# A change to a kernel

A Trainium2 kernel in raw Bass. Each change is traced through the code before it is run; then its result is given, and at the end why.

## The inputs

From the reference program:

~~~python
kernel_name = 'mk_xattn_seq_d1_seqx_r2_80a393'
~~~

The reference program's inputs, by name, type and shape:

~~~text
x: float32 [16, 512, 512]
ctx_1024: float32 [16, 512, 512]
L0_xattn_Wq: float32 [512, 512]
L0_xattn_bq: float32 [512]
L0_xattn_Wk: float32 [512, 512]
L0_xattn_bk: float32 [512]
L0_xattn_Wv: float32 [512, 512]
L0_xattn_bv: float32 [512]
L0_xattn_Wo: float32 [512, 512]
L0_xattn_bo: float32 [512]
L0_xattn_ln1_g: float32 [512]
L0_xattn_ln1_b: float32 [512]
L0_xattn_W1: float32 [512, 2048]
L0_xattn_b1: float32 [2048]
L0_xattn_W2: float32 [2048, 512]
L0_xattn_b2: float32 [512]
L0_xattn_ln2_g: float32 [512]
L0_xattn_ln2_b: float32 [512]
~~~

## The kernel

This version passes the check below. Parts that the changes do not touch are left out, as marked.

~~~python
import numpy as np
import concourse.bass as bass
from concourse import mybir
from contextlib import ExitStack
F32 = mybir.dt.float32
F32R = mybir.dt.float32r
BF16 = mybir.dt.bfloat16
U32 = mybir.dt.uint32
F16 = mybir.dt.float16
ALU = mybir.AluOpType
ACT = mybir.ActivationFunctionType
AX_X = mybir.AxisListType.X
P = 128
# ... lines 14 to 20 left out
class Item:
    def __init__(self, n, parity):
        self.n, self.parity = n, parity
def due(window, slot, slots, items, first, span=1):
    n, parity = window
    for back in range(BACK + 1):
        k = slot + slots * back - first
        if 0 <= k < span:
            at = n - back if back else n
            if not isinstance(at, int) or 0 <= at < items:
                yield Item(at, (parity - back) % 2), k
def after_first(steps):
    return [(item, k) for item, k in steps if not (isinstance(item.n, int) and item.n == 0)]
def wait_for(eng, sem, per, item, c):
    if isinstance(item.n, int):
        if per * item.n + c > 0:
            eng.wait_ge(sem, per * item.n + c)
    else:
        eng.wait_ge(sem, item.n * per + c if c else item.n * per)
def wait_for_all(eng, *waits):
    values = []
    for sem, per, item, c in waits:
        if isinstance(item.n, int):
            values.append(per * item.n + c)
        else:
            values.append(eng.snap(eng.to_reg(item.n * per + c)))
    for (sem, _, item, _), value in zip(waits, values):
        if not isinstance(item.n, int) or value > 0:
            eng.wait_ge(sem, value)
def run_windows(eng, items, emit, peeled=BACK):
    for w in range(peeled):
        emit((w, w % 2))
    with eng.Fori(0, (items - peeled) // 2) as pair:
        for parity in range(2):
            emit((pair * 2 + (peeled + parity), parity))
# ... lines 56 to 91 stand in the diff
    GROUPS = HEADS // 4
    HD = D // HEADS
    QT = S // P
    VW = 3 * HD + 2
    SLOTS = 12 * GROUPS
# ... lines 97 to 103 stand in the diff
    LIN = 32
    OUT = LIN + 4
    MAX_AT = LIN + 25
    ROW_AT = MAX_AT + 11
    ST_AT = ROW_AT + 6
    PV_AT = ST_AT + 3
    UNITS = [("v", 0), ("v", 1), ("k", 0), ("q", 0), ("v", 2), ("k", 1), ("q", 1), ("v", 3),
             ("k", 2), ("q", 2), ("k", 3), ("q", 3)]
# ... lines 112 to 120 stand in the diff
    ST_UNITS = [((0, 0),), ((1, 0), (3, 3 * P)), ((2, 0),)]
    ST_WIDTH = [4 * P, 4 * P, 2 * P]
    FIRST = [("v", None), ("c", None), ("k", LIN + 1), ("q", LIN + 5)]
    NCHUNK = 2 * KT
    CONSTS = 5 + 6 + 3 + 2
    RAW = KT
    PROBS = 4
    with ExitStack() as stack:
        def sb(name, shape, dt):
            return stack.enter_context(nc.sbuf_tensor(name, shape, dt))
        def sem(name):
            return stack.enter_context(nc.semaphore(name))
        with ExitStack() as place:
            place.enter_context(nc.sbuf_tensor("first_at", [P, 4, KT, S], F32))
            first = place.enter_context(nc.sbuf_tensor("first", [P, len(FIRST), KT, S], F32))
        acts = {"c": sb("ctxT", [P, 2, KT, S], F32R), "x": sb("xT", [P, 2, KT, S], F32R)}
        stage = sb("stage", [P, 2, 2, 2, S], F32R)
        probs = sb("probs", [P, PROBS, S], F32)
        prob_hi = sb("prob_hi", [P, 4, S], F16)
        prob_lo = sb("prob_lo", [P, 4, S], F16)
        W = {w: sb(f"w{w}", [P, 2, KT, D], F32R) for w in "vkq"}
        heads = sb("heads", [P, GROUPS, 2, 4, S], F32R)
        raw = sb("raw", [P, RAW, D], F32)
# ... lines 144 to 147 left out
        rows = sb("rows", [P, 2, 32], F32)
        osum = sb("osum", [P, QT, HD], F32)
        onorm = sb("onorm", [P, 2, QT, 4, HD], F32)
        bias = {"k": sb("bk", [P, GROUPS], F32), "q": sb("bq", [P, GROUPS], F32)}
# ... lines 152 to 156 left out
        lin_ps = stack.enter_context(nc.psum_tensor("lin_ps", [P, 2, 512], F32))
        max_ps = stack.enter_context(nc.psum_tensor("max_ps", [P, 2, 512], F32))
        st_ps = stack.enter_context(nc.psum_tensor("st_ps", [P, 2, 512], F32))
# ... lines 160 to 164 left out
        raw_loaded = [sem(f"raw_loaded{i}") for i in range(RAW)]
        hi_done = sem("hi_done")
        lo_done = sem("lo_done")
# ... lines 168 to 186 left out
        def chunk_of(kind, j):
            return {"c": 3 * KT, "x": 4 * KT}[kind] + j
# ... lines 189 to 193 left out
        block = stack.enter_context(nc.Block())
        @block.sync
        def _(sp):
            sources = {"v": weights["v"], "c": cT[0], "k": weights["k"], "q": weights["q"]}
            for g, (kind, _) in enumerate(FIRST):
# ... lines 199 to 204 left out
                if kind == "k":
                    sp.wait_ge(consts, 1)
                    sp.dma_start(ctx_rows.rearrange("(b s) d -> b s d", s=S)[:, 0, :],
# ... lines 208 to 213 stand in the diff
                return a[bass.ds(sp.snap(item.n), 1), j * P:(j + 1) * P, :].rearrange("a p s -> (a p) s")
            def emit(window):
                for s in range(SLOTS):
                    if isinstance(window[0], int) and (window[0], s) == (B + 1, EARLY):
                        sp.wait_ge(lin_step, SLOTS * B)
# ... lines 219 to 242 stand in the diff
                                         (st_done, SLOTS, item, 12 * t + 12 - SLOTS))
                            for part in range(3):
                                for i in range(4):
                                    four = stage[32 * i:32 * i + 32, t % 2, :, :, :].rearrange("p a b n -> p (a b) n")
                                    pick = (four[:, 0:3:2, :], four[:, 1:3, :], four[:, 0:4:3, :])[part]
# ... lines 248 to 256 stand in the diff
                            wait_for_all(sp, (lo_done, NCHUNK, item, chunk_of("c", j) + 1))
                            sp.dma_start(raw[:, j, :], src).then_inc(raw_loaded[j], 16)
                    for t in range(GROUPS):
                        for item, _ in due(window, s, SLOTS, B, PV_AT + 12 * t + 14):
                            f = t * P
                            if isinstance(item.n, int):
# ... lines 263 to 266 left out
                            src = onorm[:, t % 2, :, :, :].rearrange("p q h d -> p q (h d)")
                            wait_for_all(sp, (o_out, HEADS, item, 4 * t + 4))
                            sp.dma_start(dst[1:P, 0, :], src[1:P, 0, :]).then_inc(stored[t % 2], 16)
                            sp.dma_start(dst[:, 1:QT, :], src[:, 1:QT, :]).then_inc(stored[t % 2], 16)
                    for t in range(GROUPS):
                        for item, _ in due(window, s, SLOTS, B, ROW_AT + 12 * t):
                            wait_for_all(sp, (rows_ready, GROUPS, item, t + 1))
                            both = heads[96:98, t, 0, :, :].bitcast(F32).rearrange("p h (q a n) -> p (h q) a n",
                                                                                   a=P // 32, n=32)
# ... lines 276 to 285 stand in the diff
            zeros = vf[:, 0:P // 2].bitcast(BF16)
            pool.memset(onorm[0:B, 0, :, :, :].rearrange("p q h d -> p (q h d)"), 0.0).then_inc(consts, 1)
            pool.memset(vf[:, 0:P // 2], 0.0).then_inc(consts, 1)
# ... lines 289 to 308 left out
            def emit(window):
                for s in range(SLOTS):
                    for item, k in due(window, s, SLOTS, B, ST_AT, SLOTS):
# ... lines 312 to 314 left out
                        pool.tensor_tensor(prob_lo[:, k % 4, 0:w], probs[:, k % PROBS, 0:w],
                                           prob_hi[:, k % 4, 0:w], ALU.subtract).then_inc(pl_done, 1)
            run_windows(pool, B, emit)
# ... lines 318 to 324 stand in the diff
                act.activation(parts[:, 0, :], src, ACT.Copy).then_inc(hi_done, 1)
            for kind, at in FIRST:
                if at is None:
                    first_split(kind, split_first)
            act.wait_ge(const_loaded, 32)
            def emit(window):
                for s in range(SLOTS):
                    for kind, at in FIRST:
                        if isinstance(window[0], int) and (window[0], s) == (0, at):
                            first_split(kind, split_first)
                    for n, (kind, t) in enumerate(UNITS):
                        if kind == "v":
                            for item, _ in due(window, s, SLOTS, B, OUT + 4 * n):
                                wait_for(act, lin_step, SLOTS, item, 4 * n + 4)
                                wait_for(act, pv_done, SLOTS, item, 1 - SLOTS)
                                act.activation(V[:, item.parity, t, :, HD:2 * HD],
                                               lin_ps[:, n % 2, :].rearrange("p (h d) -> p h d", d=HD), ACT.Copy
                                               ).then_inc(v_hi, 1)
                            for item, _ in due(window, s, SLOTS, B, OUT + 4 * n + 1):
                                wait_for(act, lin_out, len(UNITS), item, n + 1)
                                act.activation(V[:, item.parity, t, :, 2 * HD:3 * HD],
# ... lines 346 to 353 left out
                    for j in range(KT):
                        for item, _ in after_first(due(window, s, SLOTS, B, CTX_SPLIT + 2 * j)):
# ... lines 356 to 372 left out
        def _(dve):
            def split(item, kind, j):
                wait_for(dve, hi_done, NCHUNK, item, chunk_of(kind, j) + 1)
                dve.tensor_tensor(acts[kind][:, 1, j, :], raw[:, j, :], acts[kind][:, 0, j, :], ALU.subtract
                                  ).then_inc(lo_done, 1)
            def split_first(n, src, parts):
                dve.wait_ge(hi_done, n + 1)
                dve.tensor_tensor(parts[:, 1, :], src, parts[:, 0, :], ALU.subtract).then_inc(lo_done, 1)
            for kind, at in FIRST:
# ... lines 382 to 401 stand in the diff
                dve.wait_ge(bounds.step, 3)
                dve.scalar_tensor_tensor(out=value[:, 3:4], in0=w1, scalar=evac[:, 0:1], in1=b1,
                                         op0=ALU.mult, op1=ALU.add).then_inc(bounds.step, 1)
# ... lines 405 to 419 left out
                dve.tensor_tensor(evac[:, 0:1], evac[:, 2:3], scale[:, 3:4], ALU.mult).then_inc(bounds.ready, 1)
            def emit(window):
                for s in range(SLOTS):
# ... lines 423 to 441 stand in the diff
                            wait_for(dve, max_read, NMAX * GROUPS, item, NMAX * (t + 1))
                            wait_for(dve, rows_ready, GROUPS, item, t)
                            by_head = maxima[:, t % 2, :, :].rearrange("p q h -> p h q")
# ... lines 445 to 447 left out
                            dve.scalar_tensor_tensor(out=lo.bitcast(F32R), in0=by_head, scalar=-1.0, in1=hi,
                                                     op0=ALU.mult, op1=ALU.subtract).then_inc(neg_step, 1)
                            wait_for(dve, neg_step, 2 * GROUPS, item, 2 * t + 2)
                            wait_for(dve, rows_loaded[t % 2], 128, item, 64 * (t // 2))
                            dve.transpose(rows[:, t % 2, :].bitcast(U32),
                                          negmax_parts[:, :, :, :].rearrange("p c h q -> p (c h q)").bitcast(U32)
                                          ).then_inc(rows_ready, 1)
                    for j in range(KT):
                        for item, _ in after_first(due(window, s, SLOTS, B, CTX_SPLIT + 2 * j + 2)):
# ... lines 457 to 459 left out
                    for n, (kind, t) in enumerate(UNITS):
                        if kind == "v":
                            vr = vf[:, :].rearrange("p (h d) -> p h d", d=HD)
                            for item, _ in due(window, s, SLOTS, B, OUT + 4 * n):
                                wait_for(dve, v_hi, QT, item, t + 1)
                                wait_for(dve, v_lo, QT, item, t)
                                dve.tensor_tensor(vr, lin_ps[:, n % 2, :].rearrange("p (h d) -> p h d", d=HD),
                                                  V[:, item.parity, t, :, HD:2 * HD], ALU.subtract
                                                  ).then_inc(lin_out, 1)
                            for item, _ in due(window, s, SLOTS, B, OUT + 4 * n + 2):
                                wait_for(dve, v_mid, QT, item, t + 1)
                                dve.tensor_tensor(V[:, item.parity, t, :, 0:HD], vr,
                                                  V[:, item.parity, t, :, 2 * HD:3 * HD], ALU.subtract
                                                  ).then_inc(v_lo, 1)
                        else:
                            qk = "qk".index(kind)
                            for item, _ in due(window, s, SLOTS, B, OUT + 4 * n):
                                wait_for(dve, kq_hi, len(KQ_INDEX), item, KQ_INDEX[kind, t] + 1)
                                dve.scalar_tensor_tensor(out=stage[:, t % 2, qk, 1, :], in0=lin_ps[:, n % 2, :],
                                                         scalar=bias[kind][:, t:t + 1], in1=stage[:, t % 2, qk, 0, :],
                                                         op0=ALU.add, op1=ALU.subtract).then_inc(lin_out, 1)
                    for t in range(GROUPS):
                        for item, k in due(window, s, SLOTS, B, MAX_AT + 12 * t, 12):
                            if k < NMAX:
                                q, hs = MAX_UNITS[k]
# ... lines 485 to 496 left out
                                for a, h in enumerate(hs):
                                    last = dve.tensor_tensor_reduce(
                                        out=scores[:, a, :], in0=scores[:, a, :], in1=mask_q[:, S - w:S], scale=1.0,
                                        scalar=MASKED, op0=ALU.add, op1=ALU.max, accum_out=maxima[:, t % 2, q, h:h + 1])
                                last.then_inc(max_read, 1)
                    for h in range(HEADS):
                        t, i = h // 4, h % 4
                        o = o_ps[:, h % 2, 0:QT * VW].rearrange("p (q w) -> p q w", w=VW)
                        for item, _ in due(window, s, SLOTS, B, PV_AT + 3 * h + 3):
                            wait_for(dve, pv_done, SLOTS, item, 3 * h + 3)
                            wait_for(dve, o_out, HEADS, item, h)
                            dve.tensor_reduce(osum[:, :, :],
                                              o[:, :, 0:3 * HD].rearrange("p q (c d) -> p q d c", c=3),
                                              AX_X, ALU.add).then_inc(o_step, 1)
# ... lines 511 to 522 left out
        def _(pe):
            pe.wait_ge(consts, CONSTS)
            def scores_for_max(item, t, k):
                q, hs = MAX_UNITS[k]
# ... lines 527 to 535 left out
                for a, i in enumerate(hs):
                    last = pe.matmul(max_ps[:, bank, a * w:(a + 1) * w], heads[0:96, t, 0, i, q * P:(q + 1) * P],
                                     heads[0:96, t, 1, i, 0:w], start=(q > 0 and a == 0), stop=(a == len(hs) - 1),
                                     skip_group_check=True)
                last.then_inc(max_done, 1)
            def linear(window, s):
                for n, (kind, t) in enumerate(UNITS):
                    a = acts["x" if kind == "q" else "c"]
                    for item, j in due(window, s, SLOTS, B, LIN + 4 * n, 4):
                        first = isinstance(item.n, int) and item.n == 0
                        if n == 0 and first:
                            pe.wait_ge(lo_done, KT + j + 1)
                        elif n in (0, UNITS.index(("q", 0))):
                            wait_for(pe, lo_done, NCHUNK, item, chunk_of("cx"[n > 0], j) + 1)
                        elif first and (kind, t) == ("k", 0) and j == 0:
                            pe.wait_ge(lo_done, 3 * KT)
                        if j == 0:
                            wait_for(pe, lin_out, len(UNITS), item, n - 1)
                        for m, (aw, aa) in enumerate(((0, 0), (0, 1), (1, 0))):
                            if kind == "v":
                                last = pe.matmul(lin_ps[:, n % 2, :], a[:, aw, j, t * P:(t + 1) * P],
                                                 W[kind][:, aa, j, :], start=(j == 0 and m == 0),
                                                 stop=(j == KT - 1 and m == 2))
                            else:
                                last = pe.matmul(lin_ps[:, n % 2, :], W[kind][:, aw, j, t * P:(t + 1) * P],
                                                 a[:, aa, j, :], start=(j == 0 and m == 0),
                                                 stop=(j == KT - 1 and m == 2))
                        last.then_inc(lin_step, 1)
# ... lines 564 to 568 left out
            def transposed_scores(window, s, opens):
                for item, k in due(window, s, SLOTS, B, ST_AT, SLOTS):
# ... lines 571 to 575 left out
                    for m, (kt, at) in enumerate(ST_UNITS[c]):
                        w = S - kt * P
                        last = pe.matmul(st_ps[:, k % 2, at:at + w], heads[0:98, t, 1, i, kt * P:(kt + 1) * P],
                                         heads[0:98, t, 0, i, kt * P:S], start=(opens and m == 0), stop=not opens,
                                         skip_group_check=True)
                    if not opens:
                        last.then_inc(st_done, 1)
            def values(window, s):
                for item, k in due(window, s, SLOTS, B, PV_AT, SLOTS):
# ... lines 585 to 590 left out
                    for m, (kt, at) in enumerate(ST_UNITS[c]):
                        for q in range(kt, QT):
# ... lines 593 to 597 left out
                            last = pe.matmul(o[:, HD:3 * HD + 1], prob_lo[:, k % 4, col:col + P],
                                             v[:, HD:3 * HD + 1], start=False, stop=(c == 2),
                                             skip_group_check=True)
                    last.then_inc(pv_done, 1)
            def masks(window, s, opens):
                for item, k in due(window, s, SLOTS, B, ST_AT, SLOTS):
# ... lines 604 to 607 left out
                    last = pe.matmul(tiles, identb[:, :], mask_k[:, 0:len(unit), :] if k % 3 else mask_k0[:, :, :],
                                     start=opens, stop=not opens, skip_group_check=True)
                    if not opens:
                        last.then_inc(st_done, 1)
# ... lines 612 to 629 left out
class Early:
    def __init__(self, nc, stack, d, ff):
        self.RAW, self.U, self.bytes = 4, 2, 0
        with ExitStack() as place:
            def sb(name, shape):
                self.bytes += 4 * int(np.prod(shape[1:]))
                return place.enter_context(nc.sbuf_tensor(name, shape, F32))
            self.raw = sb("raw2", [P, self.RAW, d])
            self.o_in = sb("o_in", [P, self.U, d])
            self.x_in = sb("x_in", [P, self.U, d])
            self.vec = {v: sb("vec_" + v, [P, d]) for v in FRONT_VECTORS + BACK_VECTORS}
            self.b1c = sb("b1c", [P, ff // P])
            self.bvc = sb("bvc", [P, d // P])
        self.stored = [stack.enter_context(nc.semaphore(f"stored{i}")) for i in range(2)]
        self.raw_loaded = [stack.enter_context(nc.semaphore(f"w_loaded{i}")) for i in range(self.RAW)]
        self.o_loaded = [stack.enter_context(nc.semaphore(f"o_loaded{u}")) for u in range(self.U)]
        self.x_loaded = stack.enter_context(nc.semaphore("x_loaded"))
        self.front_loaded = stack.enter_context(nc.semaphore("front_loaded"))
        self.back_loaded = stack.enter_context(nc.semaphore("back_loaded"))
    def load_blocks(self, sp, u, rows, loaded):
        for b in range(P // 32):
            src = rows.rearrange("(a t) (j b f) -> b t j a f", t=32, f=32, b=P // 32)[b]
            dst = self.o_in[32 * b:32 * b + 32, u, :].rearrange("t (j a f) -> t j a f", f=32, a=P // 32)
            sp.dma_start(dst, src).then_inc(loaded[u], 16)
# ... lines 654 to 657 left out
    def load(self, sp, ctx_rows, x, wo, b1, bv, vectors):
        T = self.U * P
        self.load_tokens(sp, ctx_rows[0:T, :], x[0:T, :])
        for n in range(self.RAW):
            sp.dma_start(self.raw[:, n, :], wo[n * P:(n + 1) * P, :]).then_inc(self.raw_loaded[n], 16)
        for names, loaded in ((FRONT_VECTORS, self.front_loaded), (BACK_VECTORS, self.back_loaded)):
            for v in names:
                sp.dma_start(self.vec[v][:, :], vectors[v].rearrange("(a n) -> a n", a=1).to_broadcast([P, x.shape[1]])
                             ).then_inc(loaded, 16)
        sp.dma_start(self.b1c[:, :], b1).then_inc(self.front_loaded, 16)
        sp.dma_start(self.bvc[:, :], bv).then_inc(self.front_loaded, 16)
def feed(nc, ctx_rows, all_stored, x, wo, w1, w2, early, out, bounds):
    N, D = x.shape
    FF = w1.shape[1]
    KT, FT = D // P, FF // P
    U = early.U
    T = U * P
    CHUNKS = N // T
    SLOTS = FT
    assert early.RAW == KT
    assert D == 512 and FT == 16 and N % T == 0 and CHUNKS % 2 == 0 and CHUNKS > BACK
    LOAD = 0
    ADD_BO = 2
    OTR = 2
    PROJ = 5
    RES = 7
# ... lines 684 to 695 stand in the diff
        def sem(name):
            return stack.enter_context(nc.semaphore(name))
        sb("early", [P, early.bytes], mybir.dt.uint8)
        raw, o_in, x_in, vec, b1c, bvc = early.raw, early.o_in, early.x_in, early.vec, early.b1c, early.bvc
        raw_loaded, o_loaded, x_loaded = early.raw_loaded, early.o_loaded, early.x_loaded
        front_loaded, back_loaded = early.front_loaded, early.back_loaded
        x1_rows = nc.dram_tensor("x1_rows", [T, D], F32, kind="Internal").ap()
        Wo = sb("Wo", [P, 2, KT, D], F32R)
        W1 = sb("W1", [P, 2, KT, FF], F16)
        W2 = sb("W2", [P, 2, FT, D], F16)
        turned = sb("turned", [P, 2, 2, KT, T], F32R)
        x1_halves = sb("x1_halves", [P, 2, 2, KT, T], F16)
# ... lines 708 to 715 stand in the diff
        mv = sb("mv", [P, 2, U, 2], F32)
        gate = sb("gate", [P, 2, 1], F32)
        sd = sb("sd", [P, 2, U], F32)
        ve = sb("ve", [P, 2, U], F32)
        rs = sb("rs", [P, 2, 3, U], F32)
        acc = stack.enter_context(nc.psum_tensor("acc", [P, 2, U, 512], F32))
        h_ps = stack.enter_context(nc.psum_tensor("h_ps", [P, 2, 512], F32))
        front = stack.enter_context(nc.psum_tensor("front", [P, 2, 512], F32))
# ... lines 724 to 748 left out
        h_lo = sem("h_lo")
        ffn_done = sem("ffn_done")
# ... lines 751 to 777 left out
        def _(sp):
# ... lines 779 to 784 left out
            def emit(window):
                for s in range(SLOTS):
# ... lines 787 to 798 left out
                    for n in weights_due(window, s):
                        if n + RAW < len(chunks):
                            sp.wait_ge(w_lo, n + 1)
                            sp.dma_start(raw[:, n % RAW, :], chunks[n + RAW][0]).then_inc(raw_loaded[n % RAW], 16)
# ... lines 803 to 827 left out
        def _(act):
# ... lines 829 to 831 left out
            def emit(window):
                for s in range(SLOTS):
                    for kind, at in ((0, OTR), (1, X1_TURN)):
                        for u in range(U):
                            for item, _ in due(window, s, SLOTS, CHUNKS, at + (1 + 2 * u, u)[kind]):
                                n = U * kind + u
                                both = turned[:, item.parity, :, :, u * P:(u + 1) * P]
                                if kind:
                                    wait_for(act, x1_turned, U, item, u + 1)
                                    wait_for(act, h_done, FT, item, -FT)
                                    act.activation(x1_halves[:, item.parity, 0, :, u * P:(u + 1) * P],
# ... lines 843 to 845 left out
                                else:
                                    wait_for(act, ctx_turned, U, item, u + 1)
                                    wait_for(act, proj_done, U, item, -U)
                                    if isinstance(item.n, int) and item.n == 1:
                                        act.wait_ge(bv_done, 1)
                                act.activation(both[:, 0, :, :], block_turned[:, :, :], ACT.Copy).then_inc(turned_hi, 1)
                    if isinstance(window[0], int) and (window[0], s) == (0, OTR + 1):
                        act.wait_ge(front_loaded, 16 * (len(FRONT_VECTORS) + 2))
                        act.activation(bv_parts[:, 0, :, :], bvc[:, :].unsqueeze(2).to_broadcast([P, KT, P]), ACT.Copy
                                       ).then_inc(bv_hi, 1)
                    for n in weights_due(window, s):
                        act.wait_ge(raw_loaded[n % RAW], 16 * (n // RAW + 1))
                        if n < KT:
                            act.activation(chunks[n][1][:, 0, :], raw[:, n % RAW, :], ACT.Copy).then_inc(w_hi, 1)
                        else:
                            act.activation(chunks[n][1][:, 0, :], raw[:, n % RAW, :], ACT.Copy, scale=weight_scale[n]
# ... lines 862 to 864 left out
                    for item, _ in due(window, s, SLOTS, CHUNKS, RES2 + 1):
                        root(1, item)
                    for item, f in due(window, s, SLOTS, CHUNKS, FFN1, FT):
# ... lines 868 to 878 stand in the diff
        @block.vector
        def _(dve):
            def statistics(norm, item, u, tile):
                dve.bn_stats(stats[:, norm, u, :], tile).then_inc(ln_step[norm], 1)
            def variance(norm, item, tiles):
# ... lines 884 to 889 left out
                for u, tile in enumerate(tiles):
                    dve.scalar_tensor_tensor(out=tile, in0=tile, scalar=mv[:, norm, u, 0:1],
                                             in1=vec[f"g{norm + 1}"][:, :], op0=ALU.subtract, op1=ALU.mult
                                             ).then_inc(ln_scaled[norm], 1)
            def normalise(norm, item, tiles):
# ... lines 895 to 906 left out
                for u, tile in enumerate(tiles):
# ... lines 908 to 916 left out
            def emit(window):
                for s in range(SLOTS):
# ... lines 919 to 934 left out
                    for kind, at in ((0, OTR), (1, X1_TURN)):
                        for u in range(U):
                            for item, _ in due(window, s, SLOTS, CHUNKS, at + (1 + 2 * u, u)[kind]):
                                n = U * kind + u
                                wait_for(dve, turned_hi, 2 * U, item, n + 1)
                                if kind:
                                    both = x1_halves[:, item.parity, :, :, u * P:(u + 1) * P]
                                    dve.scalar_tensor_tensor(out=both[:, 1, :, :], in0=block_turned[:, :, :],
                                                             scalar=scale_x1, in1=both[:, 0, :, :], op0=ALU.mult,
                                                             op1=ALU.subtract).then_inc(turned_lo, 1)
# ... lines 945 to 948 left out
                    if isinstance(window[0], int) and (window[0], s) == (0, OTR + 1):
                        dve.wait_ge(bv_hi, 1)
                        dve.tensor_tensor(bv_parts[:, 1, :, :], bvc[:, :].unsqueeze(2).to_broadcast([P, KT, P]),
                                          bv_parts[:, 0, :, :], ALU.subtract).then_inc(bv_lo, 1)
                    for n in weights_due(window, s):
# ... lines 954 to 958 left out
                        else:
                            dve.scalar_tensor_tensor(out=dst[:, 1, :], in0=raw[:, n % RAW, :], scalar=weight_scale[n],
                                                     in1=dst[:, 0, :], op0=ALU.mult, op1=ALU.subtract
                                                     ).then_inc(w_lo, 1)
                    for u in range(U):
                        for item, _ in due(window, s, SLOTS, CHUNKS, RES + 2 * u):
# ... lines 965 to 967 left out
                            tile = x1[:, item.parity, u, :]
# ... lines 969 to 971 left out
                            if u == U - 1:
                                variance(0, item, [x1[:, item.parity, v, :] for v in range(U)])
                    for item, _ in due(window, s, SLOTS, CHUNKS, NORM1):
                        normalise(0, item, [x1[:, item.parity, u, :] for u in range(U)])
                    for item, _ in due(window, s, SLOTS, CHUNKS, RES2):
                        if isinstance(item.n, int) and item.n == 0:
                            dve.wait_ge(back_loaded, 16 * len(BACK_VECTORS))
                        for u in range(U):
                            wait_for(dve, ffn_done, FT, item, FT)
                            wait_for(dve, b2_added, U, item, u + 1)
                            wait_for(dve, y_stored, 16, item, 0)
                            dve.scalar_tensor_tensor(out=y[:, u, :], in0=acc[:, item.parity, u, :], scalar=y_evac,
                                                     in1=x1[:, item.parity, u, :], op0=ALU.mult, op1=ALU.add
# ... lines 985 to 987 left out
                        variance(1, item, [y[:, u, :] for u in range(U)])
                    for item, _ in due(window, s, SLOTS, CHUNKS, RES2 + 1):
# ... lines 990 to 996 stand in the diff
        def _(pe):
            def emit(window):
                for s in range(SLOTS):
                    if isinstance(window[0], int) and (window[0], s) == (0, BV_AT):
                        pe.wait_ge(bv_lo, 1)
                        pe.wait_ge(w_lo, KT)
                        for j in range(KT):
                            for m, (aa, aw) in enumerate(((0, 0), (0, 1), (1, 0))):
                                last = pe.matmul(front[:, 1, :], bv_parts[:, aa, j, :], Wo[:, aw, j, :],
                                                 start=(j == 0 and m == 0), stop=(j == KT - 1 and m == 2))
                        last.then_inc(bv_done, 1)
                    for u in range(U):
                        for item, half in due(window, s, SLOTS, CHUNKS, PROJ + 2 * u, 2):
                            if half == 0:
                                wait_for(pe, turned_lo, 2 * U, item, u + 1)
                                wait_for(pe, res_done, U, item, u + 1 - U)
                                if u == 1 and isinstance(item.n, int) and item.n == 0:
                                    pe.wait_ge(bo_step, 3)
                                if isinstance(item.n, int) and item.n == 0:
                                    pe.wait_ge(w_lo, KT)
                            for j in range(half * KT // 2, (half + 1) * KT // 2):
                                for m, (aa, aw) in enumerate(((0, 0), (0, 1), (1, 0))):
                                    last = pe.matmul(front[:, u, :], turned[:, item.parity, aa, j, u * P:(u + 1) * P],
                                                     Wo[:, aw, j, :], start=(j == 0 and m == 0),
                                                     stop=(j == KT - 1 and m == 2))
                            if half:
                                last.then_inc(proj_done, 1)
                    for item, f in due(window, s, SLOTS, CHUNKS, FFN1, FT):
                        if f == 0:
                            wait_for(pe, turned_lo, 2 * U, item, 2 * U)
                        if isinstance(item.n, int) and item.n == 0:
                            pe.wait_ge(w_lo, w1_chunks(f))
                        wait_for(pe, h_out, FT, item, f + 1 - 2)
                        for j in range(KT):
                            for m, (aw, aa) in enumerate(((0, 0), (0, 1), (1, 0))):
                                last = pe.matmul(h_ps[:, f % 2, 0:T], W1[:, aw, j, f * P:(f + 1) * P],
                                                 x1_halves[:, item.parity, aa, j, :], start=(j == 0 and m == 0),
                                                 stop=(j == KT - 1 and m == 2))
                        last.then_inc(h_done, 1)
                    for item, f in due(window, s, SLOTS, CHUNKS, FFN2, FT):
                        if f == 0:
                            wait_for(pe, y_done, U, item, -U)
                        if isinstance(item.n, int) and item.n == 0:
                            pe.wait_ge(w_lo, w2_chunks(f))
# ... lines 1041 to 1059 stand in the diff
                               lambda sp: early.load(sp, ctx_rows, a["x"], a["Wo"], a["b1"], a["bv"], vectors),
                               bounds)
        feed(nc, ctx_rows, all_stored, a["x"], a["Wo"], a["W1"], a["W2"], early, out, bounds)
def kernel(**inputs):
# ... lines 1064 to 1067 left out
    def columns(v):
        return v.reshape(-1, P).T
    x, ctx = given("x"), given("ctx_1024")
    b, s, d = x.shape
    w = {n: given("L0_xattn_" + n) for n in ("Wq", "Wk", "Wv", "Wo", "W1", "W2", "bq", "bk", "bv", "bo", "b1", "b2",
# ... lines 1073 to 1079 stand in the diff
    for name in INPUTS:
        arrays["in_" + name] = np.ascontiguousarray(layout[name])
        args[name] = nc.dram_tensor("in_" + name, arrays["in_" + name].shape, F32, kind="ExternalInput").ap()
    out = nc.dram_tensor("out", [b * s, d], F32, kind="ExternalOutput").ap()
# ... lines 1084 to 1086 left out
~~~

## The check

Each version is built for the chip and then run in the instruction-level simulator with its race detector on. The run must end, and the outputs must be finite and agree with the reference within bounds. A version can fail by a data race, a semaphore race, a deadlock, NaN or inf, wrong values, a read of memory that it has not written, or a refusal by the build. The simulator fills memory that was never written with NaN and refuses most reads of bytes that still belong to an earlier tile.

## Change 1, to the kernel above

~~~diff
--- before.py
+++ after.py
@@ -56,36 +56,34 @@
     for w in range(items, items + BACK):
         emit((w, w % 2))
 class Bounds:
-    def __init__(self, nc, stack, w1, w2, b1, g1, be1, d):
+    def __init__(self, nc, stack, w1, w2, b1, g1, be1):
         def sb(name, shape, dt=F32):
             return stack.enter_context(nc.sbuf_tensor(name, shape, dt))
         def sem(name):
             return stack.enter_context(nc.semaphore(name))
-        self.chunk = sb("scan_chunk", [P, 512])
-        self.part = sb("scan_part", [P, 1])
+        self.large = [w1.rearrange("r (c n) -> (r c) n", n=512), w2.rearrange("r (c n) -> (r c) n", n=512)]
+        b1_cols, norm_cols = b1.shape[1], g1.shape[0] // P
+        self.small_at = [(b1, slice(0, b1_cols))]
+        for n, v in enumerate((g1, be1)):
+            at = b1_cols + n * norm_cols
+            self.small_at.append((v.rearrange("(p n) -> p n", p=P), slice(at, at + norm_cols)))
+        self.b1_part, self.norm_part = slice(0, b1_cols), slice(b1_cols, b1_cols + 2 * norm_cols)
+        self.small = sb("scan_small", [P, b1_cols + 2 * norm_cols])
+        self.part = sb("scan_part", [P, 2])
         self.top = sb("scan_top", [P, 4])
         self.value = sb("scale_value", [P, 4])
         self.power = sb("scale_power", [P, 4])
         self.scale = sb("scale", [P, 4])
         self.evac = sb("scale_evac", [P, 4])
-        self.rows = nc.dram_tensor("scan_rows", [2, P], F32, kind="Internal").ap()
+        self.rows = nc.dram_tensor("scan_rows", [P, 4], F32, kind="Internal").ap()
         self.cleared = sem("scan_cleared")
-        self.loaded = sem("scan_loaded")
+        self.small_loaded = sem("scan_small_loaded")
         self.seen = sem("scan_seen")
         self.kept = sem("scan_kept")
         self.spread = sem("scan_spread")
+        self.gathered = sem("scan_gathered")
         self.step = sem("scale_step")
         self.ready = sem("scales_ready")
-        self.small = [(v[n * 512:(n + 1) * 512].rearrange("(a n) -> a n", a=1).to_broadcast([P, 512]), column)
-                      for v, column in ((b1, 2), (g1, 3), (be1, 3)) for n in range(v.shape[0] // 512)]
-        self.large = [w1.rearrange("r (c n) -> (r c) n", n=512), w2.rearrange("r (c n) -> (r c) n", n=512)]
-    def load(self, sp, src):
-        sp.dma_start(self.chunk[:, :], src).then_inc(self.loaded, 16)
-    def look(self, dve):
-        return dve.tensor_reduce(self.part[:, :], self.chunk[:, :], AX_X, ALU.max, apply_absolute_value=True)
-    def keep(self, dve, column):
-        top = self.top[:, column:column + 1]
-        return dve.tensor_tensor(top, top, self.part[:, :], ALU.max)
 def attention(nc, xT, cT, weights, biases, ctx_rows, stored, load_early, bounds):
     B, D, S = xT.shape
     KT = D // P
@@ -97,7 +95,7 @@
     SCALE = float(HD) ** -0.5
     PROB_BIAS = PROB_BITS * float(np.log(2.0))
     assert D == S == 512 and HD == 32 and B % 2 == 0 and B > BACK
-    CTX_LOAD = 0
+    CTX_LOAD = 8
     CTX_SPLIT = 24
     X_LOAD = 28
     X_SPLIT = 37
@@ -112,9 +110,9 @@
     KQ_INDEX = {u: n for n, u in enumerate(u for u in UNITS if u[0] != "v")}
     GROUP_READY = {t: OUT + 4 * UNITS.index(("q", t)) + 1 for t in range(GROUPS)}
     EARLY = ROW_AT + 12 * (GROUPS - 1) + 1 - 2 * SLOTS
-    SCAN = [(14, 20), (38, 44)]
-    SCANS = len(SCAN)
-    SMALL = len(bounds.small)
+    SCAN_LOAD = 44
+    SCAN_LOOK = SLOTS + 6
+    SCANS = len(bounds.large)
     MAX_UNITS = [(0, (0, 1, 2, 3)), (1, (0, 1)), (1, (2, 3)), (2, (0,)), (2, (1,)), (2, (2,)), (2, (3,)),
                  (3, (0,)), (3, (1,)), (3, (2,)), (3, (3,))]
     NMAX = len(MAX_UNITS)
@@ -208,6 +206,8 @@
                                  onorm[0:B, 0, :, :, :].rearrange("p q h d -> p (q h d)")).then_inc(first_rows, 16)
                     for i in range(KT):
                         sp.dma_start(raw[:, i, :], xT[0, i * P:(i + 1) * P, :]).then_inc(raw_loaded[i], 16)
+            for src, at in bounds.small_at:
+                sp.dma_start(bounds.small[:, at], src).then_inc(bounds.small_loaded, 16)
             def source(a, item, j):
                 if isinstance(item.n, int):
                     return a[item.n, j * P:(j + 1) * P, :]
@@ -219,24 +219,21 @@
                         for i in range(2):
                             sp.wait_ge(stored[i], 32 * GROUPS // 2)
                         load_early(sp)
-                    for n, (at, _) in enumerate(SCAN):
-                        for item, _ in due(window, s, SLOTS, B, at):
+                    for item, _ in due(window, s, SLOTS, B, SCAN_LOAD):
+                        for n in range(SCANS):
                             whole = bounds.large[n]
                             if isinstance(item.n, int):
                                 src = whole[item.n * P:(item.n + 1) * P, :]
                             else:
                                 src = whole[bass.ds(sp.snap(item.n * P), P), :]
-                            wait_for_all(sp, (bounds.seen, SCANS, item, SMALL + n))
-                            bounds.load(sp, src)
-                    if isinstance(window[0], int) and (window[0], s) == (B, 2):
-                        sp.wait_ge(bounds.kept, SMALL + SCANS * B)
-                        for n in range(SCANS):
-                            sp.dma_start(bounds.rows[n:n + 1, :].rearrange("a p -> p a"), bounds.top[:, n:n + 1]
-                                         ).then_inc(bounds.spread, 16)
-                        sp.wait_ge(bounds.spread, 16 * SCANS)
-                        sp.dma_start(bounds.chunk[:, 0:SCANS * P],
-                                     bounds.rows.rearrange("a p -> (a p)").rearrange("(a n) -> a n", a=1)
-                                     .to_broadcast([P, SCANS * P])).then_inc(bounds.loaded, 16)
+                            wait_for_all(sp, (lo_done, NCHUNK, item, chunk_of("x", n) + 1))
+                            sp.dma_start(raw[:, n, :], src).then_inc(raw_loaded[n], 16)
+                    if isinstance(window[0], int) and (window[0], s) == (B, SCAN_LOOK - SLOTS + 2):
+                        sp.wait_ge(bounds.kept, B)
+                        sp.dma_start(bounds.rows, bounds.top[:, :]).then_inc(bounds.spread, 16)
+                        sp.wait_ge(bounds.spread, 16)
+                        sp.dma_start(raw[:, 0, :], bounds.rows.rearrange("p c -> (p c)").rearrange("(a n) -> a n", a=1)
+                                     .to_broadcast([P, 4 * P])).then_inc(bounds.gathered, 16)
                     for t in range(GROUPS):
                         for item, _ in due(window, s, SLOTS, B, GROUP_READY[t]):
                             wait_for_all(sp, (lin_out, len(UNITS), item, UNITS.index(("q", t)) + 1),
@@ -248,9 +245,11 @@
                                     sp.dma_start(heads[32 * part:32 * part + 32, t, :, i, :].bitcast(F32),
                                                  pick.bitcast(F32)).then_inc(heads_loaded[t], 16)
                     for j in range(KT):
-                        for item, _ in after_first(due(window, s, SLOTS, B, CTX_LOAD + 2 * j)):
+                        for item, _ in after_first(due(window, s, SLOTS, B, CTX_LOAD + j)):
                             src = source(cT, item, j)
                             wait_for_all(sp, (lo_done, NCHUNK, item, chunk_of("x", j) + 1 - NCHUNK))
+                            if j < SCANS:
+                                pass
                             sp.dma_start(raw[:, j, :], src).then_inc(raw_loaded[j], 16)
                         for item, _ in after_first(due(window, s, SLOTS, B, X_LOAD + 2 * j)):
                             src = source(xT, item, j)
@@ -276,10 +275,6 @@
                             for a in range(P // 32):
                                 sp.dma_start(both[:, :, a, :], rows[32 * a:32 * a + 32, t % 2, :]
                                              ).then_inc(rows_loaded[t % 2], 16)
-            for n, (src, _) in enumerate(bounds.small):
-                if n:
-                    sp.wait_ge(bounds.seen, n)
-                bounds.load(sp, src)
             run_windows(sp, B, emit)
         @block.gpsimd
         def _(pool):
@@ -318,7 +313,7 @@
         @block.scalar
         def _(act):
             def split(item, kind, j):
-                wait_for(act, raw_loaded[j], 32, item, 16 if kind == "x" else 0)
+                wait_for(act, raw_loaded[j], 48 if j < SCANS else 32, item, 16 if kind == "x" else 0)
                 act.activation(acts[kind][:, 0, j, :], raw[:, j, :], ACT.Copy).then_inc(hi_done, 1)
             def split_first(n, src, parts):
                 act.wait_ge(first_loaded[n], 16)
@@ -382,20 +377,11 @@
                 if at is None:
                     first_split(kind, split_first)
             dve.wait_ge(const_loaded, 32)
-            dve.memset(bounds.top[:, :], 0.0).then_inc(bounds.cleared, 1)
-            for n, (_, column) in enumerate(bounds.small):
-                dve.wait_ge(bounds.loaded, 16 * (n + 1))
-                if n:
-                    dve.wait_ge(bounds.kept, n)
-                else:
-                    dve.wait_ge(bounds.cleared, 1)
-                bounds.look(dve).then_inc(bounds.seen, 1)
-                dve.wait_ge(bounds.seen, n + 1)
-                bounds.keep(dve, column).then_inc(bounds.kept, 1)
+            dve.memset(bounds.top[:, 0:SCANS], 0.0).then_inc(bounds.cleared, 1)
             def scales(dve):
                 w1, w2, b1, norm = (bounds.top[:, n:n + 1] for n in range(4))
                 value, power, scale, evac = bounds.value, bounds.power, bounds.scale, bounds.evac
-                dve.wait_ge(bounds.kept, SMALL + SCANS * B + 1)
+                dve.wait_ge(bounds.kept, B + 1)
                 dve.tensor_scalar(value[:, 0:2], bounds.top[:, 0:2], 1e-12, None, ALU.max).then_inc(bounds.step, 1)
                 dve.tensor_scalar(value[:, 2:3], norm, NORM_BOUND, 1e-12, ALU.mult, ALU.max).then_inc(bounds.step, 1)
                 dve.tensor_scalar(evac[:, 0:1], norm, 2.0 * D, None, ALU.mult).then_inc(bounds.step, 1)
@@ -423,19 +409,26 @@
                     for kind, at in FIRST:
                         if isinstance(window[0], int) and (window[0], s) == (0, at):
                             first_split(kind, split_first)
-                    for n, (_, at) in enumerate(SCAN):
-                        for item, _ in due(window, s, SLOTS, B, at):
-                            wait_for(dve, bounds.loaded, 16 * SCANS, item, 16 * (SMALL + n + 1))
-                            wait_for(dve, bounds.kept, SCANS, item, SMALL + n)
-                            bounds.look(dve).then_inc(bounds.seen, 1)
-                            wait_for(dve, bounds.seen, SCANS, item, SMALL + n + 1)
-                            bounds.keep(dve, n).then_inc(bounds.kept, 1)
-                    if isinstance(window[0], int) and (window[0], s) == (B, 12):
-                        dve.wait_ge(bounds.loaded, 16 * (SMALL + SCANS * B + 1))
-                        dve.tensor_reduce(bounds.top[:, 0:SCANS],
-                                          bounds.chunk[:, 0:SCANS * P].rearrange("p (a n) -> p a n", n=P), AX_X, ALU.max
+                    if isinstance(window[0], int) and (window[0], s) == (0, SLOTS - 1):
+                        dve.wait_ge(bounds.small_loaded, 16 * len(bounds.small_at))
+                        for column, at in ((2, bounds.b1_part), (3, bounds.norm_part)):
+                            dve.tensor_reduce(bounds.top[:, column:column + 1], bounds.small[:, at], AX_X, ALU.max,
+                                              apply_absolute_value=True).then_inc(bounds.cleared, 1)
+                    for item, _ in due(window, s, SLOTS, B, SCAN_LOOK):
+                        for n in range(SCANS):
+                            wait_for(dve, raw_loaded[n], 48, item, 32)
+                        wait_for(dve, bounds.kept, 1, item, 0)
+                        dve.tensor_reduce(bounds.part[:, :], raw[:, 0:SCANS, :], AX_X, ALU.max,
+                                          apply_absolute_value=True).then_inc(bounds.seen, SCANS)
+                        wait_for(dve, bounds.seen, SCANS, item, SCANS)
+                        if isinstance(item.n, int) and item.n == 0:
+                            dve.wait_ge(bounds.cleared, 3)
+                        top = bounds.top[:, 0:SCANS]
+                        dve.tensor_tensor(top, top, bounds.part[:, :], ALU.max).then_inc(bounds.kept, 1)
+                    if isinstance(window[0], int) and (window[0], s) == (B, SCAN_LOOK - SLOTS + 10):
+                        dve.wait_ge(bounds.gathered, 16)
+                        dve.tensor_reduce(bounds.top[:, :], raw[:, 0, :].rearrange("p (r c) -> p c r", c=4), AX_X, ALU.max
                                           ).then_inc(bounds.kept, 1)
-                    if isinstance(window[0], int) and (window[0], s) == (B, 14):
                         scales(dve)
                     for t in range(GROUPS):
                         for item, _ in due(window, s, SLOTS, B, ROW_AT + 12 * t):
@@ -684,12 +677,14 @@
     NORM1 = 10
     X1_TURN = 14
     FFN1 = 16
-    FFN2 = FFN1 + 2
+    FFN2 = FFN1 + 4
     RES2 = FFN2 + FT
     STORE = RES2 + 4
     W1Q = FF // 512
     RAW = early.RAW
     PEELED = 4
+    HS = 8
+    HF = 4
     with ExitStack() as stack:
         def sb(name, shape, dt):
             return stack.enter_context(nc.sbuf_tensor(name, shape, dt))
@@ -708,8 +703,8 @@
         b1s = sb("b1s", [P, FT], F32)
         block_turned = sb("block_turned", [P, KT, P], F32)
         x1 = sb("x1", [P, 2, U, D], F32)
-        hf = sb("hf", [P, 2, T], F32)
-        hs = sb("hs", [P, 4, 2, T], F16)
+        hf = sb("hf", [P, HF, T], F32)
+        hs = sb("hs", [P, HS, 2, T], F16)
         y = sb("y", [P, U, D], F32)
         bo_row0 = sb("bo_row0", [P, D], F32)
         stats = sb("stats", [P, 2, U, 6], F32)
@@ -868,11 +863,11 @@
                         if isinstance(item.n, int) and item.n == 0 and f == 0:
                             act.wait_ge(b1_scaled, 1)
                         wait_for(act, h_done, FT, item, f + 1)
-                        wait_for(act, h_lo, FT, item, f + 1 - 2)
-                        wait_for(act, ffn_done, FT, item, f + 1 - 4)
-                        act.activation(hf[:, f % 2, :], h_ps[:, f % 2, 0:T], ACT.Relu,
+                        wait_for(act, h_lo, FT, item, f + 1 - HF)
+                        wait_for(act, ffn_done, FT, item, f + 1 - HS)
+                        act.activation(hf[:, f % HF, :], h_ps[:, f % 2, 0:T], ACT.Relu,
                                        bias=b1s[:, f:f + 1], scale=h_evac)
-                        act.activation(hs[:, f % 4, 0, :], h_ps[:, f % 2, 0:T], ACT.Relu,
+                        act.activation(hs[:, f % HS, 0, :], h_ps[:, f % 2, 0:T], ACT.Relu,
                                        bias=b1s[:, f:f + 1], scale=h_evac).then_inc(h_out, 1)
             act.wait_ge(bounds.ready, 1)
             run_windows(act, CHUNKS, emit, PEELED)
@@ -990,7 +985,7 @@
                         normalise(1, item, [y[:, u, :] for u in range(U)])
                     for item, f in due(window, s, SLOTS, CHUNKS, FFN1, FT):
                         wait_for(dve, h_out, FT, item, f + 1)
-                        dve.tensor_tensor(hs[:, f % 4, 1, :], hf[:, f % 2, :], hs[:, f % 4, 0, :], ALU.subtract
+                        dve.tensor_tensor(hs[:, f % HS, 1, :], hf[:, f % HF, :], hs[:, f % HS, 0, :], ALU.subtract
                                           ).then_inc(h_lo, 1)
             run_windows(dve, CHUNKS, emit, PEELED)
         @block.tensor
@@ -1041,19 +1036,19 @@
                         wait_for(pe, h_lo, FT, item, f + 1)
                         for u in range(U):
                             for m, (aa, aw) in enumerate(((0, 0), (0, 1), (1, 0))):
-                                last = pe.matmul(acc[:, item.parity, u, :], hs[:, f % 4, aa, u * P:(u + 1) * P],
+                                last = pe.matmul(acc[:, item.parity, u, :], hs[:, f % HS, aa, u * P:(u + 1) * P],
                                                  W2[:, aw, f, :], start=(f == 0 and m == 0),
                                                  stop=(f == FT - 1 and m == 2))
                         last.then_inc(ffn_done, 1)
             run_windows(pe, CHUNKS, emit, PEELED)
-INPUTS = ["xT", "cT", "x", "Wq", "Wk", "Wv", "Wo", "W1", "W2", "bq", "bk", "bv", "b1", "b1_row",
+INPUTS = ["xT", "cT", "x", "Wq", "Wk", "Wv", "Wo", "W1", "W2", "bq", "bk", "bv", "b1",
           "bo", "g1", "be1", "b2", "g2", "be2"]
 def build(nc, a, out):
     tokens, d = a["x"].shape
     ctx_rows = nc.dram_tensor("ctx_rows", [tokens, d], F32, kind="Internal").ap()
     vectors = {v: a[v] for v in FRONT_VECTORS + BACK_VECTORS}
     with ExitStack() as stack:
-        bounds = Bounds(nc, stack, a["W1"], a["W2"], a["b1_row"], a["g1"], a["be1"], d)
+        bounds = Bounds(nc, stack, a["W1"], a["W2"], a["b1"], a["g1"], a["be1"])
         early = Early(nc, stack, d, a["W1"].shape[1])
         all_stored = attention(nc, a["xT"], a["cT"], {w: a["W" + w] for w in "vkq"}, {w: a["b" + w] for w in "kq"},
                                ctx_rows, early.stored,
@@ -1073,7 +1068,7 @@
                                              "ln1_g", "ln1_b", "ln2_g", "ln2_b")}
     layout = {"xT": x.transpose(0, 2, 1), "cT": ctx.transpose(0, 2, 1), "x": x.reshape(b * s, d),
               "Wq": w["Wq"], "Wk": w["Wk"], "Wv": w["Wv"], "Wo": w["Wo"], "W1": w["W1"], "W2": w["W2"],
-              "bq": columns(w["bq"]), "bk": columns(w["bk"]), "bv": columns(w["bv"]), "b1": columns(w["b1"]), "b1_row": w["b1"],
+              "bq": columns(w["bq"]), "bk": columns(w["bk"]), "bv": columns(w["bv"]), "b1": columns(w["b1"]),
               "bo": w["bo"], "g1": w["ln1_g"], "be1": w["ln1_b"], "b2": w["b2"], "g2": w["ln2_g"], "be2": w["ln2_b"]}
     nc = bacc.Bacc("TRN2", target_bir_lowering=False, num_devices=1, dynamic_dma_scratch_size=2048)
     arrays, args = {}, {}
~~~

### Trace

1. The hunks, in order:
- `Bounds` drops `chunk`, `load`, `look` and `keep`. It adds `small` ([P, 24]), a two-column `part`, DRAM `rows` of [P, 4], and semaphores `small_loaded` and `gathered`.
- `CTX_LOAD` goes from 0 to 8. `SCAN` becomes `SCAN_LOAD = 44` and `SCAN_LOOK = SLOTS + 6`.
- SP loads the small vectors before the windows. The scan loads now go into `raw[:, n, :]` on `raw_loaded[n]`, and the gather goes into `raw[:, 0, :]`.
- The context load moves to slot `CTX_LOAD + j`, with a new `if j < SCANS: pass`. The old small-load loop goes.
- ACT's `split` counts 48 per item for j < 2.
- DVE: memset of `top[:, 0:2]`, small reduces, a joint scan reduce, and a final reduce of the gather.
- Feed: `FFN2 = FFN1 + 4`, `hf` ring 4, `hs` ring 8. `b1_row` is dropped.

2. Sizes. D = 512 and HD = 32 give HEADS = 16, GROUPS = 4, SLOTS = 48, KT = 4. `b1` comes from `columns`, so [128, 16]. `g1.shape[0] // P` = 4. The slices are 0:16, 16:20 and 20:24, which fill `scan_small` exactly, and three DMAs give `small_loaded` 48, the value waited for. No name is read unwritten.

3. Space. `scan_chunk` frees 2048 B. In the feed, `hf` grows from 2048 to 4096 B and `hs` from 4096 to 8192 B. The large printed feed buffers (`Wo` 16 KiB, `W1` 32, `W2` 32, `turned` 16, `x1_halves` 8, `x1` 8, early about 28, the rest about 20) sum to roughly 160 KiB. That leaves ample room below about 208 KiB.

4. Do the new `raw_loaded` counts agree? For j = 0 the intended sequence is x_0 (16), scan_0 (32), c_1 (48), x_1 (64), scan_1 (80), c_2 (96). ACT waits `48*n` for c and `48*n + 16` for x; DVE's look waits `48*n + 32`. The numbers match, provided that each load is finished before the next is issued, since all three share one semaphore.

5. Slot 0 of `raw` over the first trip:
- The x_0 load is issued before the windows. ACT then DVE split it, incrementing `lo_done`.
- w0 s44: SP waits `(lo_done, NCHUNK, item, chunk_of("x", n) + 1)` and issues scan_0 into `raw[:, 0, :]`. Both readers of x_0 are past, because DVE's lo split itself waits on ACT's `hi_done`. This handover closes.
- w1 s6: DVE looks at scan_0 (54 = 48 + 6), reading `raw[:, 0:SCANS, :]` and then incrementing `seen` by 2.
- w1 s8: SP issues c_1 into the same `raw[:, 0, :]`.

6. What holds c_1 back behind scan_0 and its look? The only wait is `(lo_done, NCHUNK, item, chunk_of("x", j) + 1 - NCHUNK)`. For item 1 this is chunk_of("x", 0) + 1 = 16 + 1 = 17, the lo split of x_0. That is the very same value which scan_0's load already waited for. The guarded branch is `pass`, so it gives no wait on `bounds.seen`. In the old code this wait sufficed, as nothing but x_0 stood in that slot; the scan had its own `chunk` and its own `seen` wait.

7. Could another SP wait between w0 s44 and w1 s8 give the order? `GROUP_READY[0]` = 36 + 12 + 1 = 49, so w1 s1 waits `lin_out` ≥ 4. DVE makes that at OUT + 12 = 48, w1 s0, ahead of its look at s6. `GROUP_READY[1]` = 61 is s13, too late. Rows for item 0: ROW_AT = 57 + 11 = 68, s20, too late. Stores: PV_AT + 14 = 91, s43, too late. X loads for item 1 come at s28. Context j = 1 at s9 waits for 18, again x_0's. None of these orders c_1 behind the look of scan_0, and no SP wait names `raw_loaded`.

8. Does being on one queue help? No. The Trainium skill, on DMA ("Two DMAs through the same engine are not ordered"), says that when a later descriptor completes, an earlier one is only certain to have finished reading, and that the completion semaphore is the ordering available. So scan_0's and c_1's writes to `raw[:, 0, :]` are unordered. DVE's reduce over `raw[:, 0:2, :]` is likewise unordered against c_1's write. The same holds for j = 1.

9. The counter suffers too: with scan_0 and c_1 both in flight on `raw_loaded[0]`, DVE's `≥ 32` can be filled partly by c_1's increments. This is the shared-semaphore hazard which the skill's DMA page describes. It follows from the same missing wait. c_1's bytes are written before its increment, so the memory conflict comes first in time.

10. Middle trip: item 1's scan at w1 s44, its look at w2 s6, c_2 at w2 s8. The store at 103 = w2 s7 waits `o_out` ≥ 8 for item 0, which DVE makes for h = 7 no earlier than 77 + 24 = 101, w2 s5. The line that increments `o_out` is left out, so whether its slot lies past the look is open. Window 1 does not need this answer: no such store is due there. At the last trip no context load follows; the gather at (B, 8) waits `kept` ≥ B, after the look at (B, 6), so its overwrite of `raw[:, 0, :]` is ordered.

11. The remaining scan steps. The `part` rewrite waits `kept` ≥ n; the keep waits `seen` ≥ 2n + 2 and, for item 0, `cleared` ≥ 3 (memset plus two reduces at w0 s47). The gather's DRAM read waits `spread` ≥ 16. Viewed as `(r c) -> c r` with c = 4, 512 elements give [P, 4, 128], reduced to [P, 4]; `kept` reaches B + 1, which `scales` waits for. `then_inc(bounds.seen, SCANS)` adds 2 from a compute instruction, whereas the skill gives compute increments as 1; no printed line shows a builder refusal, so this stays a small doubt.

12. Feed rings. ACT writes `hf[f % 4]` after `h_lo` ≥ 16n + f - 3, so use f - 4 is read. It writes `hs[f % 8]` after `ffn_done` ≥ 16n + f - 7, so use f - 8 is finished. FFN2 at 20 + f runs 4 slots behind, within the `hs` ring. RES2 = 36 reads `x1` of item n at window n+2, s4, before RES overwrites that parity at s7; the wait between the two stands in left-out lines. These close.

13. Weighing. The rings, counts, gather and space hold. The context load in window 1 overwrites raw slots 0 and 1 with nothing ordering it behind the scan's DMA or DVE's look, whatever the timing. The semaphore ambiguity is second, stale or mixed values a consequence. The forecast is a data race on `raw`, first met around w1 s8.

Verdict before the run: it fails with a data race (chance of passing: 4 in 100).

### Result

The version failed with a data race.

~~~text
RaceCondition: Single-core race (core 0)
WRITE(raw) without proper synchronization with prior op READ(raw) which is DVE instruction #31, but this WRITE is only synchronized with DVE instructions through #29. The current op is SDMA packets on HWDGE queue of SP (qSPDynamicHW) engines 0,1,2,3,4,5,6,7,8,9,10,11,12,13,14,15 (#40 on engine 0).
Prior Instruction I-3350 : DVE TensorReduce out=[dt.float32@scan_part_set:[[2, 128], [1, 2]]] in=[dt.float32@raw_set:[[2048, 128], [512, 2], [1, 512]]] op=AluOpType.max axis=AxisListType.X apply_absolute_value=True  update:S[scan_seen]+=2
Current Instruction I-97 :  SP DMACopy wait:S[lo_done]>=17 out=[dt.float32@raw_set:[[2048, 128], [1, 512]]] in=[dt.float32@in_cT_set+262144:[[512, 128], [1, 512]]] queue=qSPDynamicHW mode=Copy oob_is_err=True cce_op=AluOpType.bypass single_packet=False ant_dge_precooked=True  update:S[raw_loaded0]+=16
~~~

## Trying a fix

Steps 6 and 13 found this: SP's I-97, waiting only `lo_done` >= 17, is c_1's load into `raw[:, 0, :]`; DVE's TensorReduce I-3350 is scan_0's look, marked by `scan_seen`. The branch holding `pass` has to supply that wait for j = 0 and 1.

~~~diff
--- before.py
+++ after.py
@@ -250,5 +250,5 @@
                             wait_for_all(sp, (lo_done, NCHUNK, item, chunk_of("x", j) + 1 - NCHUNK))
                             if j < SCANS:
-                                pass
+                                wait_for_all(sp, (bounds.seen, SCANS, item, 0))
                             sp.dma_start(raw[:, j, :], src).then_inc(raw_loaded[j], 16)
                         for item, _ in after_first(due(window, s, SLOTS, B, X_LOAD + 2 * j)):
~~~

Item n's context load now waits `seen` >= 2n, the look of item n - 1, itself behind both scan loads. This orders the overwrite and leaves `raw_loaded` at 48n when the load is issued. The look stands at slot 6 and needs only loads from slot 44 before, so no cycle is visible. The next increment of `seen` needs item n's scan, issued after this wait. Left-out feed waits and SP's registers for one more snapped value remain risks. Chance of passing: 88 in 100.

The patched version passed the check.

The check passes, so its race detector accepts the order and the builder the extra wait; the patched version was not run on a chip. The patch cures the fault; SP now holds the loads behind it until the look is done. Two slips in the forecast: "leaves `raw_loaded` at 48n when the load is issued" should be 48n - 16 (32 for c_1), and "needs only loads" omits the look's wait on `kept` and DVE's queue order.

## Why change 1 failed

The deciding rule, which the message states, is that a write needs an ordering with the earlier read. Before the change the scan had its own `chunk` and its own `seen` wait, so the wait on x's lo split covered every use of `raw` that a context load could meet.

A chip would be exposed too: the Trainium skill's DMA page gives the completion semaphore as the ordering between DMAs, and its architecture page calls unsynchronised access a real hazard.

The trace in hindsight. The cause was reached before the run. Step 6 decided it, with the value 17 and the empty branch, and step 7 shut the other SP waits between w0 s44 and w1 s8.

The message confirms the look against c_1. It does not name the pair of DMA writes in step 8 or the shared counter in step 9; both follow from the code. The patched version has neither, because c_1 now waits for a look that itself waited for `raw_loaded` 32. The doubt in step 11 is settled for build and simulator: I-3350 carries `update:S[scan_seen]+=2`, and the patched version keeps it. Step 10 left item 1's order open on a left-out line. Step 12's `RES` write rests on left-out lines.

To carry over. When a new load is moved into a buffer that others already reuse, check that the next writer is ordered after the new reader, by its own wait or through others, and not just after the older reader its wait was written for. If that wait counts a semaphore, recount its base from every increment.
